# A change to a kernel

A Trainium2 kernel in raw Bass. Each change is traced through the code before it is run; then its result is given, and at the end why.

## The inputs

From the reference program:

~~~python
kernel_name = 'mk_vit_tower_postln_d1_tok_img1024_r4_62faad'
~~~

The reference program's inputs, by name, type and shape:

~~~text
x: float32 [64, 3, 96, 96]
L0_tok_g1: float32 [768]
L0_tok_b1: float32 [768]
L0_tok_W_mlp: float32 [768, 256]
L0_tok_b_mlp: float32 [256]
L0_tok_g2: float32 [256]
L0_tok_b2: float32 [256]
L0_attn_ln0_w: float32 [256]
L0_attn_ln0_b: float32 [256]
L0_attn_ln1_w: float32 [4, 256]
L0_attn_ln1_b: float32 [4, 256]
L0_attn_ln2_w: float32 [4, 256]
L0_attn_ln2_b: float32 [4, 256]
L0_attn_time_decay: float32 [4, 256]
L0_attn_time_first: float32 [4, 256]
L0_attn_tmk: float32 [4, 256]
L0_attn_tmv: float32 [4, 256]
L0_attn_tmr: float32 [4, 256]
L0_attn_Wk: float32 [4, 256, 256]
L0_attn_Wv: float32 [4, 256, 256]
L0_attn_Wr: float32 [4, 256, 256]
L0_attn_Wo: float32 [4, 256, 256]
L0_attn_cmk: float32 [4, 256]
L0_attn_cmr: float32 [4, 256]
L0_attn_Wck: float32 [4, 1024, 256]
L0_attn_Wcv: float32 [4, 256, 1024]
L0_attn_Wcr: float32 [4, 256, 256]
L0_ffn_ln1_g: float32 [256]
L0_ffn_ln1_b: float32 [256]
L0_ffn_Wqkv: float32 [256, 768]
L0_ffn_Wproj: float32 [256, 256]
L0_ffn_ln2_g: float32 [256]
L0_ffn_ln2_b: float32 [256]
L0_ffn_Wgate: float32 [256, 8]
L0_ffn_W1: float32 [8, 256, 1024]
L0_ffn_b1: float32 [8, 1024]
L0_ffn_W2: float32 [8, 1024, 256]
L0_ffn_b2: float32 [8, 256]
~~~

## The kernel

This version passes the check below. Parts that the changes do not touch are left out, as marked.

~~~python
from contextlib import ExitStack
import concourse.bass as bass
from concourse import mybir
P = 128
D = 256
NB = D // P
IMAGES, T = 64, 36
N = IMAGES * T
CHUNKS = 4
CI = IMAGES // CHUNKS
CT = CI * T
HALF = CT // 2
TILES = [(0, 128), (128, 128), (256, 128), (384, 128), (512, 64)]
NT = len(TILES)
GROUPS = [(0, 1), (2, 3), (4,)]
LAYERS = 4
FF = 1024
FB = FF // P
PATCH = 768
KP = PATCH // P
TP = T + 1
CP = CI * TP
# ... lines 23 to 28 stand in the diff
class Made:
    def __init__(self, sem, per, steps=CHUNKS, ahead=1):
        self.sem, self.per, self.steps, self.ahead = sem, per, steps, ahead
    def at(self, step, j=None):
        layer, c = step
        j = self.per if j is None else j
        if isinstance(layer, int):
            return self.per * (self.steps * layer + c + self.ahead) + j
        return layer * (self.steps * self.per) + (self.per * (c + self.ahead) + j)
def later(step, k):
    return step[0], step[1] + k
def bass_vit_tower(nc, t, out):
    with ExitStack() as ctx:
        def sb(name, shape, dt=F32):
            return ctx.enter_context(nc.sbuf_tensor(name, shape, dt))
        X = sb("X", [P, CHUNKS * NT, D])
        H0 = sb("H0", [P, CHUNKS * NT, D])
        ident = sb("ident", [P, P])
        half_neg = sb("half_neg", [P, 8])
# ... lines 48 to 55 left out
def tokenizer(nc, t, X, H0, ident, half_neg):
    EPS_TOK, EPS_0 = -1e-05, 1e-05
    with ExitStack() as ctx:
        def sb(name, shape, dt=F32):
            return ctx.enter_context(nc.sbuf_tensor("tok_" + name, shape, dt))
        sems = []
        def sem(name):
            sems.append(ctx.enter_context(nc.semaphore("tok_" + name)))
            return sems[-1]
        W = sb("W", [P, KP, D])
        ones = sb("ones", [P, P])
        b1c = sb("b1c", [P, KP, P])
        g1b1 = sb("g1b1", [P, 2, KP])
        rows = sb("rows", [P, 5, D])
# ... lines 70 to 76 stand in the diff
        Y = sb("Y", [P, NT, D])
        Z = sb("Z", [P, NT, D])
        Z0 = sb("Z0", [P, NT, D])
        Z1 = sb("Z1", [P, NT, D])
        psY = ctx.enter_context(nc.psum_tensor("tok_psY", [P, NT, 512], F32))
        psC = ctx.enter_context(nc.psum_tensor("tok_psC", [P, 2, 512], F32))
        w_in = sem("w_in")
        p_in = [sem("p_in0"), sem("p_in1")]
        const = sem("const")
        carrier = sem("carrier")
        diag0 = sem("diag0")
        w_scaled = sem("w_scaled")
        col_mean = sem("col_mean")
        w_ready = sem("w_ready")
# ... lines 91 to 98 stand in the diff
        h0_scaled = sem("h0_scaled")
        h0_made = sem("h0_made")
        h0_mv = sem("h0_mv")
        z0_made = sem("z0_made")
# ... lines 103 to 108 stand in the diff
                nc.sync.dma_start(W[:], t["W_mlp"]).then_inc(w_in, 16)
                nc.sync.dma_start(g1b1[:], t["g1b1"]).then_inc(w_in, 16)
                nc.sync.dma_start(rows[:], t["rows"]).then_inc(w_in, 16)
                with nc.sync.Fori(0, CHUNKS // pair) as n:
                    for c in range(pair):
                        sp.wait_ge(y_ready, n * (pair * NT) + 1)
                        sp.sem_inc(carrier, 1)
                        sp.wait_ge(patch_mv, n * pair + 1)
                        nc.sync.dma_start(pT[c][:], t["patchesT"][bass.ds(n * pair + c, 1)]
                                          .rearrange("a p k n -> p (a k) n")).then_inc(p_in[c], 16)
                        src = t["patches"][bass.ds(n * pair + c, 1)].rearrange("a n f -> (a n) f")
                        nc.sync.dma_start(pR[c][:, 0:4, :], src[0:512, :].rearrange("(i p) f -> p i f", p=P)
                                          ).then_inc(p_in[c], 16)
                        nc.sync.dma_start(pR[c][0:64, 4, :], src[512:576, :]).then_inc(p_in[c], 16)
            @block.gpsimd
            def _(pool):
                pool.sem_inc(x_made, 1)
                nc.gpsimd.memset(ones[:], 1.0).then_inc(const, 1)
                nc.gpsimd.memset(half_neg[:], -0.5).then_inc(const, 1)
                nc.gpsimd.memset(ident[:], 0.0).then_inc(diag0, 1)
                nc.gpsimd.memset(mv[:], 1.0).then_inc(const, 1)
                pool.wait_ge(diag0, 1)
                nc.gpsimd.affine_select(out=ident[:], in_=ident[:], compare_op=ALU.not_equal, fill=1.0, base=0,
# ... lines 132 to 142 stand in the diff
                        nc.gpsimd.tensor_tensor(mid(i, r), src(i, r), rows[0:r, row, :], ALU.mult).then_inc(scaled, 1)
                    for i, (_, r) in enumerate(TILES):
# ... lines 145 to 160 stand in the diff
                dve.sem_inc(y_made, 1)
                dve.wait_ge(w_in, 48)
                dve.wait_ge(const, 4)
                for k in range(KP):
                    nc.vector.tensor_scalar(b1c[:, k, :], ones[:], g1b1[:, 1, k:k + 1], None, ALU.mult).then_inc(d, 1)
                dve.wait_ge(col_mean, 1)
                nc.vector.tensor_tensor(bias[:], psC[:, 1, 0:D], rows[:, 0, :], ALU.add).then_inc(d, 1)
                for k in range(KP):
                    nc.vector.tensor_scalar(W[:, k, :], W[:, k, :], g1b1[:, 0, k:k + 1], None, ALU.mult).then_inc(w_scaled, 1)
# ... lines 170 to 172 left out
                for k in range(KP):
                    nc.vector.tensor_tensor(W[:, k, :], W[:, k, :], Y[:, 0, :], ALU.subtract).then_inc(w_ready, 1)
                def statistics(n, c, k, src, ready, done, base):
                    for i, (_, r) in enumerate(TILES):
                        dve.wait_ge(ready, n * (pair * NT) + (c * NT + i + 1 + (ready is y_made)))
                        a = nc.vector.bn_stats(st[0:r, i, 0, :], src(i, r))
                    a.then_inc(d, 1)
                    dve.wait_ge(d, base)
                    dve.sem_inc(carrier, 1)
                    for i, (_, r) in enumerate(TILES):
# ... lines 183 to 221 stand in the diff
                pe.wait_ge(w_in, 48)
                pe.wait_ge(d, KP)
                for k in range(KP):
                    a = nc.tensor.matmul(psC[:, 1, 0:D], b1c[:, k, :], W[:, k, :], start=(k == 0), stop=(k == KP - 1))
                a.then_inc(col_mean, 1)
                pe.wait_ge(w_scaled, KP)
                for k in range(KP):
                    a = nc.tensor.matmul(psC[:, 0, 0:D], ones[:], W[:, k, :], start=(k == 0), stop=(k == KP - 1))
# ... lines 230 to 245 left out
def rwkv(nc, t, X, ident, half_neg):
    EPS = 1e-05
    with ExitStack() as ctx:
        def sb(name, shape, dt=F32):
            return ctx.enter_context(nc.sbuf_tensor("rw_" + name, shape, dt))
        def psum(name, shape):
            return ctx.enter_context(nc.psum_tensor("rw_" + name, shape, F32))
        def sem(name):
            return ctx.enter_context(nc.semaphore("rw_" + name))
        def made(name, per, ahead=1):
            return Made(sem(name), per, ahead=ahead)
# ... lines 257 to 272 left out
        vr = sb("vr", [P, 2, NT])
# ... lines 274 to 282 left out
        K = sb("K", [P, NB, CP])
        V = sb("V", [P, NB, CP])
        R = sb("R", [P, NB, CP])
# ... lines 286 to 288 left out
        E = sb("E", [P, 3, NB, CP])
        EV = sb("EV", [P, NB, CP])
# ... lines 291 to 298 left out
        ps_t = psum("ps_t", [P, 2, 512])
        ps_tok = psum("ps_tok", [P, 2, 512])
        pk_in = sem("pk_in")
        carrier = sem("carrier")
        pk_made = sem("pk_made")
        zeroed = sem("zeroed")
# ... lines 305 to 359 left out
        def credit(eng, *sems):
            for s in sems:
                eng.sem_inc(s.sem, s.ahead * s.per)
# ... lines 363 to 372 left out
        with nc.Block() as block:
            @block.sync
            def _(sp):
# ... lines 376 to 386 left out
                with nc.sync.Fori(0, LAYERS - 1) as l:
                    sp.wait_ge(a_ready.sem, a_ready.at((l, 3)))
                    sp.sem_inc(carrier, 1)
                    load(Wa.rearrange("p s b n -> p (s b n)"), "Wkvr", l + 1, wa_in)
                    sp.wait_ge(wo_ready.sem, wo_ready.at((l, 3)))
                    load(flat(Wo), "Wo", l + 1, wo_in)
                    sp.wait_ge(ck_ready.sem, ck_ready.at((l, 3)))
                    load(flat(Wck), "Wck", l + 1, wck_in)
                    sp.wait_ge(cr_ready.sem, cr_ready.at((l, 3)))
                    load(flat(Wcr), "Wcr", l + 1, wcr_in)
                    sp.wait_ge(cv_ready.sem, cv_ready.at((l, 3)))
# ... lines 398 to 407 stand in the diff
                pool.wait_ge(zeroed, 7)
                nc.gpsimd.memset(reset[:].rearrange("p (n t) -> p n t", t=TP)[:, :, 0:1], 2 * NEVER).then_inc(zeroed, 1)
                credit(pool, ve1, ve2, rs1_made, rs2_made, sigmoid, gated, res2)
                def root(mv, vr_, rs_, stats, ve, done, step):
                    pool.wait_ge(stats.sem, stats.at(step))
                    pool.sem_inc(carrier, 1)
                    nc.gpsimd.tensor_scalar(vr_, mv[:, :, 1], 1.0, EPS, ALU.mult, ALU.add).then_inc(ve.sem, 1)
                    pool.wait_ge(ve.sem, ve.at(step))
                    nc.gpsimd.tensor_tensor(rs_, vr_, half_neg[:, 0:NT], ALU.pow).then_inc(done.sem, 1)
                norm1 = lambda s: root(mv1, vr[:, 0, :], rs1[:], mv1_made, ve1, rs1_made, s)
                norm2 = lambda s: root(mv2, vr[:, 1, :], rs2[:], mv2_made, ve2, rs2_made, s)
                def step(s):
                    norm2(s)
                    if has(s, 2):
                        norm1(later(s, 2))
                    residual2(s)
                def residual2(s):
                    for q, tiles in enumerate(GROUPS):
                        r = TILES[tiles[0]][1]
                        of = slice(tiles[0], tiles[-1] + 1)
# ... lines 428 to 431 left out
                    for q, tiles in enumerate(GROUPS):
                        r = TILES[tiles[0]][1]
                        of = slice(tiles[0], tiles[-1] + 1)
# ... lines 435 to 448 left out
            def _(pe):
                credit(pe, t1_ready, t2_ready, a_ready, wo_ready, ck_ready, cr_ready, cv_ready)
                wait = lambda m, s, j=None: pe.wait_ge(m.sem, m.at(s, j))
                def transposes(xn, made_, ready, bank, free, s):
                    for q, tiles in enumerate(GROUPS):
                        wait(made_, s, tiles[-1] + 1)
                        free(q)
                        if TILES[tiles[0]][1] < P:
                            pe.sem_inc(carrier, 1)
                        dst = ps_t[:, bank(q), :]
                        width = sum(TILES[i][1] for i in tiles)
                        for i in tiles:
                            r = TILES[i][1]
                            at = TILES[i][0] - TILES[tiles[0]][0]
                            for b in range(NB):
                                a = nc.tensor.transpose(dst[:, b * width + at:b * width + at + r],
                                                        xn[0:r, i, b * P:(b + 1) * P], ident[0:r, 0:r])
                        a.then_inc(ready.sem, 1)
# ... lines 467 to 549 left out
                def step(s):
                    weights(wo_in, s)
                    output(s)
                    if has(s, 1):
                        weights(wa_in, later(s, 1))
                        keys(later(s, 1), range(4), later(s, -1))
                    t2(s)
                    if has(s, 1):
                        keys(later(s, 1), (4, 5), None)
                    if has(s, 2):
                        t1(later(s, 2))
                    weights(wck_in, s)
                    channel_keys(s)
                    weights(wcr_in, s)
                    channel_gate(s)
                    weights(wcv_in, s)
                    channel_values(s)
# ... lines 567 to 576 left out
            def _(act):
# ... lines 578 to 584 left out
                def evict(ready, h, par, par_copied, out_, bank, s, layer):
                    act.wait_ge(par_copied, layer + 1)
                    for q, tiles in enumerate(GROUPS):
                        width = sum(TILES[i][1] for i in tiles)
                        first = TILES[tiles[0]][0]
# ... lines 590 to 650 left out
                def step(s):
                    if has(s, 1):
                        keys(later(s, 1), range(4))
                    t2(s)
                    if has(s, 1):
                        keys(later(s, 1), (4, 5))
                    if has(s, 2):
                        t1(later(s, 2))
                    channel_keys(s, (0, 1))
                    if has(s, 1):
                        exponentials(later(s, 1), 0)
                    channel_keys(s, (2, 3))
                    if has(s, 1):
                        exponentials(later(s, 1), 1)
# ... lines 665 to 671 stand in the diff
                exponentials((0, 0), 0)
                exponentials((0, 0), 1)
                with nc.scalar.Fori(0, LAYERS - 1) as l:
                    for c in range(CHUNKS):
                        step((l, c))
                for c in range(CHUNKS):
                    step((LAYERS - 1, c))
            @block.vector
            def _(dve):
                credit(dve, res1, st1, st2, mv1_made, mv2_made, xn1_made, xn2_made, dh1, dh2, mixa, mixb, pp_made,
                       ex_made, ev_made, bb_made, aa_made, n1_made, n2_made, nu_made, c1_made, den_made, inv_made,
# ... lines 683 to 689 stand in the diff
                nc.vector.tensor_scalar(pk[:, :, CMK:CMR + 1, :], pk[:, :, CMK:CMR + 1, :], -1.0, None, ALU.add
                                        ).then_inc(pk_made, 1)
                dve.wait_ge(pk_made, 4)
                def tile(s, i):
                    return s[1] % CHUNKS * NT + i
                def statistics(s, bs, st_, mv, mv_made, ready):
                    for i, (_, r) in enumerate(TILES):
                        ready(i)
                        a = nc.vector.bn_stats(bs[0:r, i, :], X[0:r, tile(s, i), :])
                    a.then_inc(st_.sem, 1)
                    wait(st_, s)
                    dve.sem_inc(carrier, 1)
                    for i, (_, r) in enumerate(TILES):
                        a = nc.vector.bn_aggr(mv[0:r, i, :], bs[0:r, i, :])
                    a.then_inc(mv_made.sem, 1)
# ... lines 705 to 711 left out
                def statistics1(s):
                    def ready(i):
                        if i == 0 and not (isinstance(s[0], int) and CHUNKS * s[0] + s[1] < CHUNKS):
                            wait(res2, later(s, -CHUNKS))
                    statistics(s, bs1, st1, mv1, mv1_made, ready)
                def statistics2(s):
                    statistics(s, bs2, st2, mv2, mv2_made, lambda i: wait(res1, s, i + 1))
                norm1 = lambda s: normalise(s, mv1, mv1_made, rs1, rs1_made, xn1, xn1_made, t1_ready)
# ... lines 720 to 726 left out
                def differences(s, h, out_, done):
# ... lines 728 to 730 left out
                    first = lambda x: x[:, :, :].rearrange("p b (n t) -> p (b n) t", t=T)[:, :, 0:1]
# ... lines 732 to 738 left out
                def mix_a(s):
# ... lines 740 to 764 left out
                def scan(s, between=lambda: None):
# ... lines 766 to 809 left out
                    nc.vector.tensor_tensor(ys[:, :, :].rearrange("p b (n t) -> p (b n) t", t=T), tok2(K), tok2(BB),
                                            ALU.mult).then_inc(ys_made.sem, 1)
                def step(s):
                    residual1(s)
                    statistics2(s)
                    if has(s, 2):
                        statistics1(later(s, 2))
                    norm2(s)
                    if has(s, 2):
                        norm1(later(s, 2))
# ... lines 820 to 830 stand in the diff
                for c in range(CHUNKS):
                    step((LAYERS - 1, c))
def attention(nc, t, X, H0, H2, LG, exp_in, ident, half_neg):
# ... lines 834 to 845 left out
    with ExitStack() as ctx:
        def sb(name, shape, dt=F32):
            return ctx.enter_context(nc.sbuf_tensor("at_" + name, shape, dt))
        def psum(name, shape, dt=F32):
            return ctx.enter_context(nc.psum_tensor("at_" + name, shape, dt))
        def made(name, per):
            return Made(ctx.enter_context(nc.semaphore("at_" + name)), per, 1)
        def sem(name):
            return ctx.enter_context(nc.semaphore("at_" + name))
# ... lines 855 to 866 left out
        st = sb("st", [P, 3, NT, 6])
        mv = sb("mv", [P, 3, NT, 2])
        vr = sb("vr", [P, 3, NT])
        rs = sb("rs", [P, 3, NT])
        S = sb("S", [P, NT, D])
# ... lines 872 to 902 left out
        carrier = sem("carrier")
# ... lines 904 to 907 left out
        h0_made = made("h0_made", NT)
# ... lines 909 to 915 left out
        x_made = made("x_made", NT)
# ... lines 917 to 940 left out
        def credit(eng, *sems):
            for s in sems:
                eng.sem_inc(s.sem, s.per)
        combos = [(x, b, h) for x in range(2) for b in range(NB) for h in range(2)]
        SLOTS = {3: (0,), 4: (1,), 5: (2,), 6: (3,), 7: (4,), 8: (5,), 9: (6,), 10: (7,)}
        def tile(s, i):
            if isinstance(s[0], int):
                return slice((s[0] + s[1]) * NT + i, (s[0] + s[1]) * NT + i + 1)
            return bass.ds(s[0] * NT + (s[1] * NT + i), 1)
        def chunks(eng, front, first_pair, body):
            front((0, 0))
            first_pair((0, 0))
            with eng.Fori(0, CHUNKS - 1) as n:
                body((n, 0), (n, 1))
            body((CHUNKS - 1, 0), None)
# ... lines 956 to 1034 left out
                def transposes(xn, made_, ready, free, s):
                    for q, tiles in enumerate(GROUPS):
                        wait(made_, s, tiles[-1] + 1)
                        free(q)
                        if TILES[tiles[0]][1] < P:
                            pe.sem_inc(carrier, 1)
                        width = sum(TILES[i][1] for i in tiles)
                        for i in tiles:
                            r = TILES[i][1]
                            at = TILES[i][0] - TILES[tiles[0]][0]
                            for b in range(NB):
                                a = nc.tensor.transpose(ps_a[:, q % 2, b * width + at:b * width + at + r],
                                                        xn[0:r, i, b * P:(b + 1) * P], ident[0:r, 0:r])
                        a.then_inc(ready.sem, 1)
# ... lines 1049 to 1415 left out
def experts(nc, t, X, H0, H2, LG, exp_in, exp_out, out):
    EPS = 1e-05
    E = 8
# ... lines 1419 to 1421 left out
    with ExitStack() as ctx:
        def sb(name, shape, dt=F32):
            return ctx.enter_context(nc.sbuf_tensor("ex_" + name, shape, dt))
        def sem(name):
            return ctx.enter_context(nc.semaphore("ex_" + name))
# ... lines 1427 to 1444 left out
        before = sb("before", [P, E, TT], BF16)
# ... lines 1446 to 1539 left out
        S = sb("S", [P, TT, D])
        st = sb("st", [P, TT, 6])
        mv = sb("mv", [P, TT, 2])
        vr = sb("vr", [P, TT])
        rs = sb("rs", [P, TT])
# ... lines 1545 to 1551 left out
        y_made = sem("y_made")
        stored = sem("stored")
        ones_in = sem("ones_in")
        with nc.Block() as block:
# ... lines 1556 to 1579 left out
            def _(dve):
                V = nc.vector
# ... lines 1582 to 1615 left out
def expert_products(nc, t, exp_in, exp_out):
    E = 8
    TURN = 2
    with ExitStack() as ctx:
        def sb(name, shape, dt=F32):
            return ctx.enter_context(nc.sbuf_tensor("ep_" + name, shape, dt))
        def psum(name, shape, dt=F32):
            return ctx.enter_context(nc.psum_tensor("ep_" + name, shape, dt))
        def made(name, per):
            return Made(ctx.enter_context(nc.semaphore("ep_" + name)), per, TURN, TURN)
        ident = sb("ident", [P, P])
        W1 = sb("W1", [P, TURN, NB, FF])
        W2 = sb("W2", [P, TURN, FB, D])
# ... lines 1629 to 1636 stand in the diff
        ps_y = psum("ps_y", [P, 2, 512])
        diag = ctx.enter_context(nc.semaphore("ep_diag"))
        carrier = ctx.enter_context(nc.semaphore("ep_carrier"))
        w1_in = [ctx.enter_context(nc.semaphore(f"ep_w1_in{c}")) for c in range(TURN)]
        w2_in = [ctx.enter_context(nc.semaphore(f"ep_w2_in{c}")) for c in range(TURN)]
        x_in = [ctx.enter_context(nc.semaphore(f"ep_x_in{c}")) for c in range(TURN)]
# ... lines 1643 to 1650 stand in the diff
            for s in sems:
                eng.sem_inc(s.sem, s.ahead * s.per)
        with nc.Block() as block:
            @block.sync
            def _(sp):
                wait = lambda m, s, j=None: sp.wait_ge(m.sem, m.at(s, j))
                def load(c, e):
                    one = (lambda v: v[e:e + 1]) if isinstance(e, int) else (lambda v: v[bass.ds(e, 1)])
                    rows = one(exp_in[0:E * CT, :].rearrange("(e r) d -> e r d", e=E))
                    nc.sync.dma_start(xr[:, c, 0:4, :], rows[:, 0:4 * P, :].rearrange("e (i p) d -> p (e i) d", p=P)
# ... lines 1661 to 1676 left out
                with nc.sync.Fori(0, E // TURN - 1) as n:
                    for c in range(TURN):
                        store(c, (n, c), n * TURN + c)
                        load(c, n * TURN + (TURN + c))
                for c in range(TURN):
                    store(c, (E // TURN - 1, c), E - TURN + c)
                for c in range(TURN):
                    sp.wait_ge(y_stored[c], 32 + 32 * E // TURN)
            @block.gpsimd
            def _(pool):
                nc.gpsimd.memset(ident[:], 0.0).then_inc(diag, 1)
# ... lines 1688 to 1765 stand in the diff
    E, TT = 8, CHUNKS * NT
    valid = np.array([[p < TILES[i % NT][1] for i in range(TT)] for p in range(P)])
    carry = np.ones((P, E, TT), np.float32)
# ... lines 1769 to 1823 left out
~~~

## The check

Each version is built for the chip and then run in the instruction-level simulator with its race detector on. The run must end, and the outputs must be finite and agree with the reference within bounds. A version can fail by a data race, a semaphore race, a deadlock, NaN or inf, wrong values, a read of memory that it has not written, or a refusal by the build. The simulator fills memory that was never written with NaN and refuses most reads of bytes that still belong to an earlier tile.

## Change 1, to the kernel above

~~~diff
--- before.py
+++ after.py
@@ -23,6 +23,7 @@
 NEVER = -1e38
 F32 = mybir.dt.float32
 BF16 = mybir.dt.bfloat16
+F16 = mybir.dt.float16
 ALU = mybir.AluOpType
 ACT = mybir.ActivationFunctionType
 AX = mybir.AxisListType
@@ -70,7 +71,8 @@
         bias = sb("bias", [P, D])
         pT = [sb(f"pT{i}", [P, KP, CT]) for i in range(2)]
         pR = [sb(f"pR{i}", [P, NT, PATCH]) for i in range(2)]
-        st = sb("st", [P, NT, 2, 6])
+        st0 = sb("st0", [P, NT, 2, 6])
+        st = sb("st", [P, NT, 1, 6])
         mv = sb("mv", [P, 3, NT, 2])
         vr = sb("vr", [P, 3, NT])
         rs = sb("rs", [P, 3, NT])
@@ -91,8 +93,9 @@
         y_ready = sem("y_ready")
         patch_mv = sem("patch_mv")
         d = sem("d")
-        rstd = sem("rstd")
-        var_eps = sem("var_eps")
+        patch_st = sem("patch_st")
+        rstd = [sem(f"rstd{k}") for k in range(3)]
+        var_eps = [sem(f"var_eps{k}") for k in range(3)]
         y_made = sem("y_made")
         y_mv = sem("y_mv")
         z_made = sem("z_made")
@@ -103,6 +106,15 @@
         x_scaled = sem("x_scaled")
         x_made = sem("x_made")
         pair = 2
+        def tile(n, c, i):
+            at = (c * NT + i) + n * (pair * NT)
+            return slice(at, at + 1) if isinstance(n, int) else bass.ds(n * (pair * NT) + (c * NT + i), 1)
+        def chunks(eng, chunk):
+            with eng.Fori(0, CHUNKS // pair - 1) as n:
+                for c in range(pair):
+                    chunk(n, c, False)
+            for c in range(pair):
+                chunk(CHUNKS // pair - 1, c, c == pair - 1)
         with nc.Block() as block:
             @block.sync
             def _(sp):
@@ -132,11 +144,12 @@
                                         pattern=[[-1, P]], channel_multiplier=1).then_inc(const, 1)
                 pool.wait_ge(const, 4)
                 def inverse_root(n, c, k, ready, eps):
-                    pool.wait_ge(ready, n * pair + (c + 1 + (ready is patch_mv)))
+                    count = n * pair + (c + 1)
+                    pool.wait_ge(ready, count + (ready is patch_mv))
                     pool.sem_inc(carrier, 1)
-                    nc.gpsimd.tensor_scalar(vr[:, k, :], mv[:, k, :, 1], 1.0, eps, ALU.mult, ALU.add).then_inc(var_eps, 1)
-                    pool.wait_ge(var_eps, n * (3 * pair) + (3 * c + k + 1))
-                    nc.gpsimd.tensor_tensor(rs[:, k, :], vr[:, k, :], half_neg[:, 0:NT], ALU.pow).then_inc(rstd, 1)
+                    nc.gpsimd.tensor_scalar(vr[:, k, :], mv[:, k, :, 1], 1.0, eps, ALU.mult, ALU.add).then_inc(var_eps[k], 1)
+                    pool.wait_ge(var_eps[k], count)
+                    nc.gpsimd.tensor_tensor(rs[:, k, :], vr[:, k, :], half_neg[:, 0:NT], ALU.pow).then_inc(rstd[k], 1)
                 def affine(n, c, made, src, mid, dst, scaled, done, row):
                     for i, (_, r) in enumerate(TILES):
                         pool.wait_ge(made, n * (pair * NT) + (c * NT + i + 1))
@@ -145,16 +158,17 @@
                         pool.wait_ge(scaled, n * (pair * NT) + (c * NT + i + 1))
                         nc.gpsimd.tensor_tensor(dst(i, r), mid(i, r), rows[0:r, row + 1, :], ALU.add).then_inc(done, 1)
                 pool.wait_ge(w_in, 48)
-                with nc.gpsimd.Fori(0, CHUNKS // pair) as n:
-                    for c in range(pair):
-                        tile_of = lambda i: bass.ds(n * (pair * NT) + (c * NT + i), 1)
-                        inverse_root(n, c, 0, patch_mv, EPS_TOK)
-                        inverse_root(n, c, 1, y_mv, EPS_TOK)
-                        affine(n, c, z_made, lambda i, r: Z[0:r, i:i + 1, :], lambda i, r: Z0[0:r, i:i + 1, :],
-                               lambda i, r: H0[0:r, tile_of(i), :], h0_scaled, h0_made, 1)
-                        inverse_root(n, c, 2, h0_mv, EPS_0)
-                        affine(n, c, z0_made, lambda i, r: Z1[0:r, i:i + 1, :], lambda i, r: Z1[0:r, i:i + 1, :],
-                               lambda i, r: X[0:r, tile_of(i), :], x_scaled, x_made, 3)
+                def chunk(n, c, last):
+                    inverse_root(n, c, 1, y_mv, EPS_TOK)
+                    affine(n, c, z_made, lambda i, r: Z[0:r, i:i + 1, :], lambda i, r: Z0[0:r, i:i + 1, :],
+                           lambda i, r: H0[0:r, tile(n, c, i), :], h0_scaled, h0_made, 1)
+                    if not last:
+                        inverse_root(n, c + 1, 0, patch_mv, EPS_TOK)
+                    inverse_root(n, c, 2, h0_mv, EPS_0)
+                    affine(n, c, z0_made, lambda i, r: Z1[0:r, i:i + 1, :], lambda i, r: Z1[0:r, i:i + 1, :],
+                           lambda i, r: X[0:r, tile(n, c, i), :], x_scaled, x_made, 3)
+                inverse_root(0, 0, 0, patch_mv, EPS_TOK)
+                chunks(nc.gpsimd, chunk)
             @block.vector
             def _(dve):
                 dve.sem_inc(patch_mv, 1)
@@ -183,39 +197,43 @@
                         a = nc.vector.bn_aggr(mv[0:r, k, i, :], st[0:r, i, 0, :])
                     a.then_inc(done, 1)
                 first = KP + 2
-                per = 3
-                with nc.vector.Fori(0, CHUNKS // pair) as n:
-                    for c in range(pair):
-                        at = lambda j: n * (pair * per) + (first + c * per + j)
-                        dve.wait_ge(p_in[c], n * 48 + 48)
-                        for i, (_, r) in enumerate(TILES):
-                            for h in range(2):
-                                a = nc.vector.bn_stats(st[0:r, i, h, :], pR[c][0:r, i, h * (PATCH // 2):(h + 1) * (PATCH // 2)])
-                        a.then_inc(d, 1)
-                        dve.wait_ge(d, at(1))
-                        dve.sem_inc(carrier, 1)
-                        for i, (_, r) in enumerate(TILES):
-                            a = nc.vector.bn_aggr(mv[0:r, 0, i, :], st[0:r, i, :, :])
-                        a.then_inc(patch_mv, 1)
-                        dve.wait_ge(rstd, n * (3 * pair) + (3 * c + 1))
-                        for i, (_, r) in enumerate(TILES):
-                            dve.wait_ge(y_ready, n * (pair * NT) + (c * NT + i + 2))
-                            nc.vector.scalar_tensor_tensor(out=Y[0:r, i, :], in0=psY[0:r, i, 0:D], scalar=rs[0:r, 0, i:i + 1],
-                                                           in1=bias[0:r, :], op0=ALU.mult, op1=ALU.add).then_inc(y_made, 1)
-                        statistics(n, c, 1, lambda i, r: Y[0:r, i, :], y_made, y_mv, at(2))
-                        dve.wait_ge(rstd, n * (3 * pair) + (3 * c + 2))
-                        dve.wait_ge(y_mv, n * pair + (c + 1))
-                        for i, (_, r) in enumerate(TILES):
-                            nc.vector.tensor_scalar(Z[0:r, i, :], Y[0:r, i, :], mv[0:r, 1, i, 0:1], rs[0:r, 1, i:i + 1],
-                                                    ALU.subtract, ALU.mult).then_inc(z_made, 1)
-                        tile_of = lambda i: bass.ds(n * (pair * NT) + (c * NT + i), 1)
-                        statistics(n, c, 2, lambda i, r: H0[0:r, tile_of(i), :], h0_made, h0_mv, at(3))
-                        dve.wait_ge(rstd, n * (3 * pair) + (3 * c + 3))
-                        dve.wait_ge(h0_mv, n * pair + (c + 1))
-                        dve.wait_ge(x_made, n * (pair * NT) + (c * NT + 1))
-                        for i, (_, r) in enumerate(TILES):
-                            nc.vector.tensor_scalar(Z1[0:r, i:i + 1, :], H0[0:r, tile_of(i), :], mv[0:r, 2, i, 0:1],
-                                                    rs[0:r, 2, i:i + 1], ALU.subtract, ALU.mult).then_inc(z0_made, 1)
+                per = 2
+                at = lambda n, c, j: n * (pair * per) + (first + c * per + j)
+                def patch_statistics(n, c):
+                    half = c % pair
+                    dve.wait_ge(p_in[half], n * 48 + 48 * (1 + c // pair))
+                    for i, (_, r) in enumerate(TILES):
+                        for h in range(2):
+                            a = nc.vector.bn_stats(st0[0:r, i, h, :], pR[half][0:r, i, h * (PATCH // 2):(h + 1) * (PATCH // 2)])
+                    a.then_inc(patch_st, 1)
+                    dve.wait_ge(patch_st, n * pair + (c + 1))
+                    dve.sem_inc(carrier, 1)
+                    for i, (_, r) in enumerate(TILES):
+                        a = nc.vector.bn_aggr(mv[0:r, 0, i, :], st0[0:r, i, :, :])
+                    a.then_inc(patch_mv, 1)
+                def chunk(n, c, last):
+                    dve.wait_ge(rstd[0], n * pair + (c + 1))
+                    for i, (_, r) in enumerate(TILES):
+                        dve.wait_ge(y_ready, n * (pair * NT) + (c * NT + i + 2))
+                        nc.vector.scalar_tensor_tensor(out=Y[0:r, i, :], in0=psY[0:r, i, 0:D], scalar=rs[0:r, 0, i:i + 1],
+                                                       in1=bias[0:r, :], op0=ALU.mult, op1=ALU.add).then_inc(y_made, 1)
+                    statistics(n, c, 1, lambda i, r: Y[0:r, i, :], y_made, y_mv, at(n, c, 1))
+                    dve.wait_ge(rstd[1], n * pair + (c + 1))
+                    dve.wait_ge(y_mv, n * pair + (c + 1))
+                    for i, (_, r) in enumerate(TILES):
+                        nc.vector.tensor_scalar(Z[0:r, i, :], Y[0:r, i, :], mv[0:r, 1, i, 0:1], rs[0:r, 1, i:i + 1],
+                                                ALU.subtract, ALU.mult).then_inc(z_made, 1)
+                    if not last:
+                        patch_statistics(n, c + 1)
+                    statistics(n, c, 2, lambda i, r: H0[0:r, tile(n, c, i), :], h0_made, h0_mv, at(n, c, 2))
+                    dve.wait_ge(rstd[2], n * pair + (c + 1))
+                    dve.wait_ge(h0_mv, n * pair + (c + 1))
+                    dve.wait_ge(x_made, n * (pair * NT) + (c * NT + 1))
+                    for i, (_, r) in enumerate(TILES):
+                        nc.vector.tensor_scalar(Z1[0:r, i:i + 1, :], H0[0:r, tile(n, c, i), :], mv[0:r, 2, i, 0:1],
+                                                rs[0:r, 2, i:i + 1], ALU.subtract, ALU.mult).then_inc(z0_made, 1)
+                patch_statistics(0, 0)
+                chunks(nc.vector, chunk)
             @block.tensor
             def _(pe):
                 pe.sem_inc(y_ready, 1)
@@ -398,10 +416,11 @@
                     load(flat(Wcv), "Wcv", l + 1, wcv_in)
             @block.gpsimd
             def _(pool):
-                for b in (K, V, E, EV, R):
-                    nc.gpsimd.memset(b[:], 0.0).then_inc(zeroed, 1)
-                pool.wait_ge(zeroed, 5)
-                nc.gpsimd.memset(K[:].rearrange("p b (n t) -> p (b n) t", t=TP)[:, :, 0:1], NEVER).then_inc(zeroed, 1)
+                resets = lambda buf: buf.rearrange("p b (n t) -> p (b n) t", t=TP)[:, :, 0:1]
+                nc.gpsimd.memset(resets(K[:]), NEVER).then_inc(zeroed, 1)
+                nc.gpsimd.memset(resets(EV[:]), 0.0).then_inc(zeroed, 1)
+                for e in range(2):
+                    nc.gpsimd.memset(resets(E[:, e]), 0.0).then_inc(zeroed, 1)
                 nc.gpsimd.memset(reset[:], 0.0).then_inc(zeroed, 1)
                 nc.gpsimd.memset(mv1[:], 1.0).then_inc(zeroed, 1)
                 nc.gpsimd.memset(mv2[:], 1.0).then_inc(zeroed, 1)
@@ -665,7 +684,7 @@
                     channel_keys(s, (4, 5, 6, 7))
                     channel_gate(s)
                     channel_values(s)
-                act.wait_ge(zeroed, 10)
+                act.wait_ge(zeroed, 8)
                 t1((0, 0))
                 keys((0, 0), range(6))
                 t1((0, 1))
@@ -683,7 +702,7 @@
                        yr_made, ys_made)
                 wait = lambda m, s, j=None: dve.wait_ge(m.sem, m.at(s, j))
                 dve.wait_ge(pk_made, 1)
-                dve.wait_ge(zeroed, 10)
+                dve.wait_ge(zeroed, 8)
                 nc.vector.tensor_scalar(pk[:, :, DECAY, :], pk[:, :, DECAY, :], -1.0, None, ALU.mult).then_inc(pk_made, 1)
                 nc.vector.tensor_scalar(pk[:, :, TMK:TMR + 1, :], pk[:, :, TMK:TMR + 1, :], -1.0, None, ALU.add
                                         ).then_inc(pk_made, 1)
@@ -820,11 +839,12 @@
                     mix_b(s)
                     if has(s, 1):
                         scan(later(s, 1), (lambda: mix_a(later(s, 2))) if has(s, 2) else (lambda: None))
-                for c in range(2):
-                    statistics1((0, c))
-                    norm1((0, c))
-                    mix_a((0, c))
-                scan((0, 0))
+                statistics1((0, 0))
+                norm1((0, 0))
+                statistics1((0, 1))
+                mix_a((0, 0))
+                norm1((0, 1))
+                scan((0, 0), lambda: mix_a((0, 1)))
                 with nc.vector.Fori(0, LAYERS - 1) as l:
                     for c in range(CHUNKS):
                         step((l, c))
@@ -1629,8 +1649,11 @@
         b1 = sb("b1", [P, TURN, FB])
         b2 = sb("b2", [P, TURN, D])
         xr = sb("xr", [P, TURN, NT, D])
-        xT = sb("xT", [P, TURN, NB, CT])
-        hid = sb("hid", [P, FB, CT])
+        W1s = sb("W1s", [P, TURN, 2, NB, FF], F16)
+        W2s = sb("W2s", [P, TURN, 2, FB, D], F16)
+        xT = sb("xT", [P, TURN, 2, NB, CT], F16)
+        hid = sb("hid", [P, 2, CT])
+        hids = sb("hids", [P, 2, FB, CT], F16)
         y = sb("y", [P, TURN, NT, D])
         ps_h = psum("ps_h", [P, 4, 512])
         ps_t = psum("ps_t", [P, 2, 512])
@@ -1643,8 +1666,13 @@
         t_ready = made("t_ready", len(GROUPS))
         h_ready = made("h_ready", FB)
         y_ready = made("y_ready", NT)
+        t_high = made("t_high", 2 * len(GROUPS))
         t_out = made("t_out", 2 * len(GROUPS))
+        w1_high, w1_out, w2_high, w2_out = (made(x, 1) for x in ("w1_high", "w1_out", "w2_high", "w2_out"))
+        h_gelu = made("h_gelu", FB)
+        h_high = made("h_high", FB)
         h_out = made("h_out", FB)
+        PASSES = ((0, 0), (0, 1), (1, 0))
         y_out = made("y_out", NT)
         y_stored = [ctx.enter_context(nc.semaphore(f"ep_y_stored{c}")) for c in range(TURN)]
         def credit(eng, *sems):
@@ -1688,78 +1716,137 @@
                 pool.wait_ge(diag, 1)
                 nc.gpsimd.affine_select(out=ident[:], in_=ident[:], compare_op=ALU.not_equal, fill=1.0, base=0,
                                         pattern=[[-1, P]], channel_multiplier=1).then_inc(diag, 1)
+            def turns(eng, step):
+                with eng.Fori(0, E // TURN - 1) as n:
+                    for c in range(TURN):
+                        step((n, c), (n, c + 1))
+                for c in range(TURN):
+                    step((E // TURN - 1, c), (E // TURN - 1, c + 1) if c < TURN - 1 else None)
+            def loads(s):
+                return s[0] * 32 + 32 * (1 + s[1] // TURN)
             @block.tensor
             def _(pe):
                 wait = lambda m, s, j=None: pe.wait_ge(m.sem, m.at(s, j))
                 credit(pe, t_ready, h_ready, y_ready)
                 pe.wait_ge(diag, 2)
-                with nc.tensor.Fori(0, E // TURN) as n:
-                    for c in range(TURN):
-                        s = (n, c)
-                        pe.wait_ge(x_in[c], n * 32 + 32)
-                        for q, tiles in enumerate(GROUPS):
-                            wait(t_out, s, 2 * q - 2) if q == 2 else wait(t_out, later(s, -1))
-                            if TILES[tiles[0]][1] < P:
-                                pe.sem_inc(carrier, 1)
-                            width = sum(TILES[i][1] for i in tiles)
-                            for i in tiles:
-                                r = TILES[i][1]
-                                at = TILES[i][0] - TILES[tiles[0]][0]
+                def transposes(s):
+                    c = s[1] % TURN
+                    pe.wait_ge(x_in[c], loads(s))
+                    for q, tiles in enumerate(GROUPS):
+                        wait(t_out, s, 2 * q - 2) if q == 2 else wait(t_out, later(s, -1))
+                        if TILES[tiles[0]][1] < P:
+                            pe.sem_inc(carrier, 1)
+                        width = sum(TILES[i][1] for i in tiles)
+                        for i in tiles:
+                            r = TILES[i][1]
+                            at = TILES[i][0] - TILES[tiles[0]][0]
+                            for b in range(NB):
+                                a = nc.tensor.transpose(ps_t[:, q % 2, b * width + at:b * width + at + r],
+                                                        xr[0:r, c, i, b * P:(b + 1) * P], ident[0:r, 0:r])
+                        a.then_inc(t_ready.sem, 1)
+                def step(s, nxt):
+                    c = s[1]
+                    wait(t_out, s)
+                    wait(w1_out, s)
+                    for m in range(FB):
+                        wait(h_high, s, m - 1) if m >= 2 else wait(h_high, later(s, -1))
+                        for h in range(2):
+                            for k, (w, x) in enumerate(PASSES):
                                 for b in range(NB):
-                                    a = nc.tensor.transpose(ps_t[:, q % 2, b * width + at:b * width + at + r],
-                                                            xr[0:r, c, i, b * P:(b + 1) * P], ident[0:r, 0:r])
-                            a.then_inc(t_ready.sem, 1)
-                        pe.wait_ge(w1_in[c], n * 32 + 32)
-                        wait(t_out, s)
-                        for m in range(FB):
-                            wait(h_out, s, m - 1) if m >= 2 else wait(h_out, later(s, -1))
-                            for h in range(2):
-                                for b in range(NB):
-                                    a = nc.tensor.matmul(ps_h[:, 2 * (m % 2) + h, 0:HALF], W1[:, c, b, m * P:(m + 1) * P],
-                                                         xT[:, c, b, h * HALF:(h + 1) * HALF], start=(b == 0), stop=(b == NB - 1))
-                            a.then_inc(h_ready.sem, 1)
-                        pe.wait_ge(w2_in[c], n * 32 + 32)
-                        wait(h_out, s)
-                        for i, (first, r) in enumerate(TILES):
-                            wait(y_out, s, i - 1) if i >= 2 else wait(y_out, later(s, -1))
+                                    a = nc.tensor.matmul(ps_h[:, 2 * (m % 2) + h, 0:HALF], W1s[:, c, w, b, m * P:(m + 1) * P],
+                                                         xT[:, c, x, b, h * HALF:(h + 1) * HALF],
+                                                         start=(k == b == 0), stop=(k == 2 and b == NB - 1))
+                        a.then_inc(h_ready.sem, 1)
+                    if nxt:
+                        transposes(nxt)
+                    wait(w2_out, s)
+                    wait(h_out, s)
+                    for i, (first, r) in enumerate(TILES):
+                        wait(y_out, s, i - 1) if i >= 2 else wait(y_out, later(s, -1))
+                        for k, (x, w) in enumerate(PASSES):
                             for m in range(FB):
-                                a = nc.tensor.matmul(ps_y[0:r, i % 2, 0:D], hid[:, m, first:first + r], W2[:, c, m, :],
-                                                     start=(m == 0), stop=(m == FB - 1))
-                            a.then_inc(y_ready.sem, 1)
+                                a = nc.tensor.matmul(ps_y[0:r, i % 2, 0:D], hids[:, x, m, first:first + r], W2s[:, c, w, m, :],
+                                                     start=(k == m == 0), stop=(k == 2 and m == FB - 1))
+                        a.then_inc(y_ready.sem, 1)
+                transposes((0, 0))
+                turns(nc.tensor, step)
             @block.scalar
             def _(act):
                 wait = lambda m, s, j=None: act.wait_ge(m.sem, m.at(s, j))
-                credit(act, h_out)
-                with nc.scalar.Fori(0, E // TURN) as n:
-                    for c in range(TURN):
-                        s = (n, c)
-                        for m in range(FB):
-                            wait(h_ready, s, m + 1)
-                            if m == 0:
-                                wait(y_ready, later(s, -1))
-                            nc.scalar.activation(hid[:, m, :].rearrange("p (h n) -> p h n", h=2),
-                                                 ps_h[:, 2 * (m % 2):2 * (m % 2) + 2, 0:HALF], ACT.Gelu,
-                                                 bias=b1[:, c, m:m + 1]).then_inc(h_out.sem, 1)
+                credit(act, t_high, w1_high, w2_high, h_gelu, h_high)
+                def high_parts(s):
+                    c = s[1] % TURN
+                    wait(h_ready, later(s, -TURN))
+                    for q, tiles in enumerate(GROUPS):
+                        width = sum(TILES[i][1] for i in tiles)
+                        first = TILES[tiles[0]][0]
+                        wait(t_ready, s, q + 1)
+                        for b in range(NB):
+                            nc.scalar.activation(xT[:, c, 0, b, first:first + width], ps_t[:, q % 2, b * width:(b + 1) * width],
+                                                 ACT.Copy).then_inc(t_high.sem, 1)
+                    act.wait_ge(w1_in[c], loads(s))
+                    nc.scalar.activation(W1s[:, c, 0], W1[:, c], ACT.Copy).then_inc(w1_high.sem, 1)
+                    act.wait_ge(w2_in[c], loads(s))
+                    wait(y_ready, later(s, -TURN))
+                    nc.scalar.activation(W2s[:, c, 0], W2[:, c], ACT.Copy).then_inc(w2_high.sem, 1)
+                def step(s, nxt):
+                    for m in range(FB):
+                        wait(h_ready, s, m + 1)
+                        wait(h_out, s, m - 1) if m >= 2 else wait(h_out, later(s, -1))
+                        nc.scalar.activation(hid[:, m % 2, :].rearrange("p (h n) -> p h n", h=2),
+                                             ps_h[:, 2 * (m % 2):2 * (m % 2) + 2, 0:HALF], ACT.Gelu,
+                                             bias=b1[:, s[1], m:m + 1]).then_inc(h_gelu.sem, 1)
+                        wait(h_gelu, s, m + 1)
+                        if m == 0:
+                            wait(y_ready, later(s, -1))
+                        nc.scalar.activation(hids[:, 0, m, :], hid[:, m % 2, :], ACT.Copy).then_inc(h_high.sem, 1)
+                    if nxt:
+                        high_parts(nxt)
+                high_parts((0, 0))
+                turns(nc.scalar, step)
             @block.vector
             def _(dve):
                 wait = lambda m, s, j=None: dve.wait_ge(m.sem, m.at(s, j))
-                credit(dve, t_out, y_out)
-                with nc.vector.Fori(0, E // TURN) as n:
-                    for c in range(TURN):
-                        s = (n, c)
-                        wait(h_ready, later(s, -TURN))
-                        for q, tiles in enumerate(GROUPS):
-                            width = sum(TILES[i][1] for i in tiles)
-                            first = TILES[tiles[0]][0]
-                            wait(t_ready, s, q + 1)
-                            for b in range(NB):
-                                nc.vector.tensor_copy(xT[:, c, b, first:first + width], ps_t[:, q % 2, b * width:(b + 1) * width]
-                                                      ).then_inc(t_out.sem, 1)
-                        dve.wait_ge(y_stored[c], n * 32 + 32)
-                        for i, (_, r) in enumerate(TILES):
-                            wait(y_ready, s, i + 1)
-                            nc.vector.tensor_tensor(y[0:r, c, i, :], ps_y[0:r, i % 2, 0:D], b2[0:r, c, :], ALU.add
-                                                    ).then_inc(y_out.sem, 1)
+                credit(dve, t_out, w1_out, w2_out, h_out, y_out)
+                def low_rows(s):
+                    c = s[1] % TURN
+                    for q, tiles in enumerate(GROUPS):
+                        width = sum(TILES[i][1] for i in tiles)
+                        first = TILES[tiles[0]][0]
+                        for b in range(NB):
+                            wait(t_high, s, 2 * q + b + 1)
+                            of = slice(first, first + width)
+                            nc.vector.tensor_tensor(xT[:, c, 1, b, of], ps_t[:, q % 2, b * width:(b + 1) * width],
+                                                    xT[:, c, 0, b, of], ALU.subtract).then_inc(t_out.sem, 1)
+                def low_weights(s, W, Ws, high, out_):
+                    c = s[1] % TURN
+                    wait(high, s)
+                    nc.vector.tensor_tensor(Ws[:, c, 1], W[:, c], Ws[:, c, 0], ALU.subtract).then_inc(out_.sem, 1)
+                def result(s, i):
+                    c, r = s[1], TILES[i][1]
+                    wait(y_ready, s, i + 1)
+                    nc.vector.tensor_tensor(y[0:r, c, i, :], ps_y[0:r, i % 2, 0:D], b2[0:r, c, :], ALU.add).then_inc(y_out.sem, 1)
+                def step(s, nxt):
+                    for m in range(FB):
+                        wait(h_high, s, m + 1)
+                        nc.vector.tensor_tensor(hids[:, 1, m, :], hid[:, m % 2, :], hids[:, 0, m, :], ALU.subtract
+                                                ).then_inc(h_out.sem, 1)
+                    if nxt:
+                        low_rows(nxt)
+                    dve.wait_ge(y_stored[s[1]], s[0] * 32 + 32)
+                    result(s, 0)
+                    if nxt:
+                        low_weights(nxt, W1, W1s, w1_high, w1_out)
+                    result(s, 1)
+                    result(s, 2)
+                    if nxt:
+                        low_weights(nxt, W2, W2s, w2_high, w2_out)
+                    result(s, 3)
+                    result(s, 4)
+                low_rows((0, 0))
+                low_weights((0, 0), W1, W1s, w1_high, w1_out)
+                low_weights((0, 0), W2, W2s, w2_high, w2_out)
+                turns(nc.vector, step)
 def expert_arrays(a):
     import numpy as np
     F = "L0_ffn_"
~~~

### Trace

1. The diff in order.
 - `F16` added.
 - Tokenizer: `st0` holds the patch statistics and `st` shrinks to one half. `patch_st` is new, and `rstd` and `var_eps` become three semaphores each. `tile` and `chunks` peel the last pair. Pool's and Vector's bodies are reordered so that the patch statistics of chunk c+1 come inside chunk c.
 - RWKV: full memsets of K, V, E, EV, R become memsets of the reset columns of K, EV, E[0], E[1]. The `zeroed` waits go from 10 to 8, and the Vector prologue is reordered.
 - Expert products: fp16 high and low parts `W1s`, `W2s`, `xT`, `hids`; `hid` has two slots; new semaphores `t_high`, `w1_high`, `w1_out`, `w2_high`, `w2_out`, `h_gelu`, `h_high`. PE, Scalar and Vector loops are rewritten over `ps_t`, `ps_h`, `ps_y`.

2. Tokenizer counts. `inverse_root` waits `count + (ready is patch_mv)`. Vector credits `patch_mv` once, so chunk 0 waits 2, chunk 1 waits 3, chunk 3 waits 5. `var_eps[k]` and `rstd[k]` rise by one per chunk from zero, so `count` fits. `d` now takes two increments per chunk: `at(0,0,1)` = 9, `at(0,1,2)` = 12, `at(1,1,2)` = 16 with `first` = 8. Four chunks add 8 to 8, giving 16. The line that brings `d` from 7 to 8 is left out, but `first` is unchanged.

3. Does patch statistics for chunk 2, called in chunk (0,1), hang on its load? It waits `p_in[0]` at 0+48·2 = 96. SP issues that load after `y_ready` 11 and `patch_mv` 3. `y_ready` 11 is the credit plus ten tiles, all consumed by the ten `scalar_tensor_tensor` before this point. `patch_mv` 3 came from the call in chunk (0,0). For chunk 3 the call is (1,1): `p_in[1]` at 48+48 = 96. It ends without a cycle.

4. Reuse of `mv[:, 0]` and `rs[:, 0]`: chunk c waits `rstd[0]` before Y, so Pool has read `mv[:, 0]` before chunk c+1's aggregate. Pool rewrites `rs[:, 0]` only after the next `patch_mv`, which Vector increments after its Y instructions. Pool's order k=1, affine, k=0 of the next chunk, k=2 matches Vector's stats 1, Z, patch, stats 2. `st0` and `st` are distinct, and each aggregate waits for its own statistics.

5. RWKV `zeroed`: K 1, EV 2, E 3 and 4, reset 5, mv1 6, mv2 7, then `wait_ge(zeroed, 7)` and the last memset gives 8. Both waits of 8 agree. V, R and E[2] lose their reset-column zeros. Whether the scan reads those columns lies in lines 740 to 809, left out; the printed `ys` product uses `tok2` views. Nothing printed reads them.

6. RWKV prologue. Could `statistics1((0, 1))` overwrite `mv1` too early? `norm1((0, 0))` is in front of it on Vector and takes `rs1_made`, after Pool's read. `scan((0, 0), lambda: mix_a((0, 1)))` has the form used in `step`. Scalar's order t1(0,0), keys(0,0), t1(0,1), exponentials needs mix_a(0,0) then norm1(0,1), both ahead of the scan. No cycle shows.

7. Expert space: W1s and W2s add 32768 bytes, `hid` plus `hids` is 4608 above the former `hid`, and `xT` stays at 9216. The printed buffers of this stage come to about 120 KiB, with X and H0 40 KiB more. The rest is left out, so no total forms. PSUM stays 4+2+2 = 8 banks.

8. Expert reuse. `xT[c]` and `W1s[c]` are rewritten after `h_ready` of s-2; `W2s[c]` after `y_ready` of s-2. `hid[m % 2]` waits `h_out` at m-1, thus block m-2 is subtracted. `hids` block 0 waits `y_ready` of s-1. PE refills `ps_h` after `h_high`, which follows `h_gelu`. Credits are two chunks: `later((0,0),-1)` with per 8 asks 16, equal to the credit. The last step has `nxt` None and n = 3, c = 1.

9. Deadlock in the expert loop? Vector step s waits `t_high` of nxt; Scalar supplies it after PE's transposes, which PE issues before the y products. For nxt = (n,2), `loads` asks n·32+64, and SP loads c = 0 after `y_out` of (n,0), finished a step earlier. Result tiles and `y_out` alternate over two banks. It closes. Guards in 1661 to 1676 are left out, but `y_out` of (n,c) already implies every read of W1, W2, xr and b1 of that slot.

10. Operands: Scalar and Vector write fp16 only to SBUF. Matmuls have fp16 on both sides and fp32 PSUM. `start=(k == b == 0)` is true once per bank group. Three passes leave only low times low out, near 2^-22 relative, so values hold.

11. Banks of `ps_t`. Scalar reads `ps_t[:, q % 2, b * width:(b + 1) * width]` for b = 0 and b = 1 and increments `t_high` after each. Vector waits `wait(t_high, s, 2 * q + b + 1)`. For q = 0, s = (0,0): `t_high` = 12+1 lets Vector read bank 0 columns 0:256, while Scalar goes straight on to bank 0 columns 256:512. Is there a wait between these two? Scalar's loop over b has none, and Vector's wait covers b = 0 only. So the two reads overlap in one 2 KiB bank on all quadrants. The same recurs for q = 1 in bank 1 and q = 2 in bank 0.

12. Do two reads matter? The Trainium skill's "PSUM — Partial Sum Buffer" states that Scalar and Vector accesses to one bank and quadrant collide even when both are reads of disjoint columns, and that the readers then mostly get wrong data. The former kernel had Vector alone read `ps_t` here. This finding stays open.

13. Weighing. Counts, reuse and cycles close on the printed lines. The unseen reads of V and R columns are only possible faults. The unordered Scalar and Vector reads of one `ps_t` bank are present in every expert. They fail if the detector counts read against read as a bank conflict, which is the one real doubt. The forecast is a bank conflict reported at the first expert's transposed rows.

Verdict before the run: it fails with a data race (chance of passing: 45 in 100).

### Result

The version failed with a data race.

~~~text
PsumBankConflict: PSUM bank conflict (core 0): DVE READ(ep_ps_t) and the earlier Activation READ(ep_ps_t) both use PSUM bank 4, partitions 0-31, and nothing orders them: the earlier instruction is Activation instruction #1128 and engine DVE is only synchronized with Activation instructions through #1127.
Prior Instruction I-9523 : ACT Activation out=[dt.float16@ep_xT_set+576:[[4608, 128], [1, 256]]] in=[dt.float32@ep_ps_t_set+256:[[1024, 128], [1, 256]], 0, 1, 0] func=ActivationFunctionType.Copy  update:S[ep_t_high]++1
Current Instruction I-9821 : DVE TensorTensor wait:S[ep_t_high]>=13 out=[dt.float16@ep_xT_set+1152:[[4608, 128], [1, 256]]] in=[dt.float32@ep_ps_t_set:[[1024, 128], [1, 256]], dt.float16@ep_xT_set:[[4608, 128], [1, 256]]] op=AluOpType.subtract  update:S[ep_t_out]++1
~~~

## Trying a fix

Step 11 found it: Activation #1128 is Scalar's b = 1 copy, at `+256` in bank 4, and Vector's wait for 13 covers only #1127. Vector has to wait for both copies of a bank, `2 * q + NB`, 14 here; Scalar's copies need nothing from Vector's subtracts.

~~~diff
--- before.py
+++ after.py
@@ -1815,5 +1815,5 @@
                         first = TILES[tiles[0]][0]
                         for b in range(NB):
-                            wait(t_high, s, 2 * q + b + 1)
+                            wait(t_high, s, 2 * q + NB)
                             of = slice(first, first + width)
                             nc.vector.tensor_tensor(xT[:, c, 1, b, of], ps_t[:, q % 2, b * width:(b + 1) * width],
~~~

For the three groups the wait now asks 14, 16 and 18 at the first expert, so both Scalar reads of a bank end before Vector's first. PE refills bank 4 for q = 2 only after two `t_out`, hence after all four reads. Scalar's copies wait on nothing that Vector makes later, so no cycle arises, and no space is added. `ps_h` and `ps_y` each have one reader. The remaining doubt is a later fault in the left-out guards or the fp16 values. Chance of passing: 84 in 100.

The patched version passed the check.

The pass confirms that waiting for both copies of a group removes the conflict, and no further fault shows in the simulator; the patched version was not run on a chip. The patch cures the fault. It gives up only the overlap of Vector's b = 0 subtraction with Scalar's b = 1 copy, which was the conflict itself; the repeated wait at b = 1 is redundant. The rest of the change stays. The try's sentence that Scalar's copies need nothing from Vector's subtracts is too broad: Scalar's copies of the third group need Vector's two subtractions of the first group, through PE's refill of bank 4. Those subtractions come before Vector's wait for the third group, so there is still no cycle.

## Why change 1 failed

The deciding rule is in the message and in the Trainium skill's "PSUM — Partial Sum Buffer": two engines must be ordered by bank and quadrant, reads against reads included, and not by columns. By that page a chip would be harmed as well if the two reads met in time: `PSUM_COLLISION`, with mostly wrong data for the readers. Before change 1 Vector was the only reader of `ps_t`.

The trace in hindsight. Step 11 decided it and step 12 supplied the rule; both hold. The doubt in step 13, whether the detector counts read against read, is settled: it does. The patched version keeps the tokenizer, RWKV and other expert changes and passes, so in the simulator the step 5 doubt about V and R columns brings no failure. Steps 2, 5, 6, 7 and 9 rested partly on left-out lines: the eighth increment of `d`, the scan, the body of `normalise`, the full space total and the `store` guards.

To carry over. When two engines use one PSUM bank, check that each access by one is ordered before or after each access by the other wherever both touch the same 32-partition quadrant, whatever columns they use; two reads collide as well.
